# A change to a kernel

A Trainium2 kernel in Tile. Each change is traced through the code before it is run; then its result is given, and at the end why.

## The inputs

From the reference program:

~~~python
kernel_name = 'mk_adj_seq_d2_adj_256_3fcf72'
def setup_inputs(seed: int = 0):
    np.random.seed(seed)
    _w = jnp.asarray
    def _rec_inputs():
        import jax
        import jax.numpy as jnp
        _gk = jax.random.key(seed)
        x = -0.0002928 + 1 * jax.random.normal(jax.random.fold_in(_gk, 1), (16, 1024, 256), jnp.float32)
        _w = (1.0 + jnp.arange(1024, dtype=jnp.float32)) ** -0.5
        _w = _w / _w.mean()
        _pij = jnp.clip(0.0078125 * _w[:, None] * _w[None, :], 0.0, 1.0)
        _a = jax.random.uniform(jax.random.fold_in(_gk, 2), (1024, 1024)) < _pij
        _a = jnp.logical_or(_a, jnp.swapaxes(_a, -1, -2))
        _a = jnp.logical_or(_a, jnp.eye(1024, dtype=bool))
        _af = _a.astype(jnp.float32)
        _af = _af * jax.random.uniform(jax.random.fold_in(_gk, 3), (1024, 1024), jnp.float32, 0.05, 5.41998)
        adj = _af
        return x, adj
    x, adj = _rec_inputs()
    def _L0_gnn_setup():
        import jax, jax.numpy as jnp
        import numpy as np
        B, N, D_IN, D_OUT = (4, 4096, 256, 256)
        key = jax.random.key(seed)
        k1, k2, k3, k4, k5 = jax.random.split(key, 5)
        return {'data': jax.random.normal(k1, (B, N, D_IN), dtype=jnp.float32), 'bias1': jax.random.normal(k2, (N, N), dtype=jnp.float32), 'W1': jax.random.normal(k3, (D_OUT, D_IN), dtype=jnp.float32) * (1.0 / np.sqrt(D_IN)), 'W2': jax.random.normal(k4, (D_OUT,), dtype=jnp.float32) * (1.0 / np.sqrt(D_OUT)), 'b2': jax.random.normal(k5, (1,), dtype=jnp.float32) * 0.01, 'bias2': jnp.zeros((D_OUT,), dtype=jnp.float32)}
    _L0_gnn_all = _L0_gnn_setup()
    _L0_gnn_in = {k: v for k, v in _L0_gnn_all.items() if k in ('W1', 'W2', 'b2', 'bias2', )}
    del _L0_gnn_all
    def _L1_gnn_setup():
        import jax, jax.numpy as jnp
        import numpy as np
        B, C, D = (16, 128, 256)
        key = jax.random.key(seed)
        ks = jax.random.split(key, 12)
        s = 0.05
        return {'h_t': jax.random.normal(ks[0], (B, C, D), jnp.float32), 'A_a': jax.random.normal(ks[1], (C, C), jnp.float32) * s, 'A_m': jax.random.normal(ks[2], (C, C), jnp.float32) * s, 'W1': jax.random.normal(ks[3], (2 * D, D), jnp.float32) * s, 'b1': jax.random.normal(ks[4], (D,), jnp.float32) * s, 'W2': jax.random.normal(ks[5], (D, 1), jnp.float32) * s, 'b2': jax.random.normal(ks[6], (1,), jnp.float32) * s, 'Wa': jax.random.normal(ks[7], (D, D), jnp.float32) * s, 'ba': jax.random.normal(ks[8], (D,), jnp.float32) * s, 'Wm': jax.random.normal(ks[9], (D, D), jnp.float32) * s, 'bm': jax.random.normal(ks[10], (D,), jnp.float32) * s, 'beta1': jnp.float32(1.0), 'beta2': jnp.float32(1.0), 'beta3': jnp.float32(1.0)}
    _L1_gnn_all = _L1_gnn_setup()
    _L1_gnn_in = {k: v for k, v in _L1_gnn_all.items() if k in ('W1', 'b1', 'W2', 'b2', 'Wa', 'ba', 'Wm', 'bm', 'beta1', 'beta2', 'beta3', )}
    del _L1_gnn_all
    return {
        "x": x,
        "adj": adj,
        "L0_gnn_W1": _L0_gnn_in["W1"],
        "L0_gnn_W2": _L0_gnn_in["W2"],
        "L0_gnn_b2": _L0_gnn_in["b2"],
        "L0_gnn_bias2": _L0_gnn_in["bias2"],
        "L1_gnn_W1": _L1_gnn_in["W1"],
        "L1_gnn_b1": _L1_gnn_in["b1"],
        "L1_gnn_W2": _L1_gnn_in["W2"],
        "L1_gnn_b2": _L1_gnn_in["b2"],
        "L1_gnn_Wa": _L1_gnn_in["Wa"],
        "L1_gnn_ba": _L1_gnn_in["ba"],
        "L1_gnn_Wm": _L1_gnn_in["Wm"],
        "L1_gnn_bm": _L1_gnn_in["bm"],
        "L1_gnn_beta1": _L1_gnn_in["beta1"],
        "L1_gnn_beta2": _L1_gnn_in["beta2"],
        "L1_gnn_beta3": _L1_gnn_in["beta3"],
    }
~~~

## The kernel

This version passes the check below. Parts that the changes do not touch are left out, as marked.

~~~python
from contextlib import ExitStack
import concourse.bass as bass
import concourse.tile as tile
from concourse import mybir
from concourse.masks import make_identity
from concourse._compat import with_exitstack
F32 = mybir.dt.float32
AF = mybir.ActivationFunctionType
ALU = mybir.AluOpType
AX = mybir.AxisListType
PSUM = bass.MemoryType.PSUM
P = 128
BANK = 512
GRP = 32
# ... lines 15 to 21 stand in the diff
WIDTHS = (8,) * 13 + (7, 6, 5, 4, 3, 3, 2, 1)
TILES = len(WIDTHS)
SLOTS = [(t, s) for t, width in enumerate(WIDTHS) for s in range(width)]
# ... lines 25 to 31 stand in the diff
def dense_layers(
    ctx: ExitStack,
    tc: tile.TileContext,
# ... lines 35 to 38 left out
    g0_b2: bass.AP,
    g0_bias2: bass.AP,
# ... lines 41 to 52 left out
):
    nc = tc.nc
    B, N, D = x.shape
    C = N // P
    H = D // P
    V = N // BANK
    const = ctx.enter_context(tc.tile_pool(name="const", bufs=1))
    xpool = ctx.enter_context(tc.tile_pool(name="xpool", bufs=1))
    ppool = ctx.enter_context(tc.tile_pool(name="ppool", bufs=4, space=PSUM))
    ident = const.tile([P, P], F32, name="ident")
# ... lines 63 to 71 left out
    def rows(src, name):
        t = const.tile([P, src.shape[0]], F32, name=name)
        nc.gpsimd.dma_start(out=t, in_=src.partition_broadcast(P))
        return t
    w2_bc = rows(g0_W2, "w2_bc")
    b2_0 = rows(g0_b2, "b2_0")
    bias2_bc = rows(g0_bias2, "bias2_bc")
# ... lines 79 to 82 left out
    wuv = const.tile([P, 2 * H, D], F32, name="wuv")
    nc.sync.dma_start(out=wuv, in_=g1_W1.rearrange("(h p) k -> p h k", p=P))
    wa = const.tile([P, H, D], F32, name="wa")
    nc.sync.dma_start(out=wa, in_=g1_Wa.rearrange("(h p) e -> p h e", p=P))
    wm = const.tile([P, H, D], F32, name="wm")
# ... lines 88 to 95 left out
    b2_1 = rows(g1_b2, "b2_1")
    be1 = rows(beta1, "be1")
    be2 = rows(beta2, "be2")
    be3 = rows(beta3, "be3")
    bz = rows(g1_ba, "ba_bc")
    bm_bc = rows(g1_bm, "bm_bc")
# ... lines 102 to 105 left out
    w1T = const.tile([P, H, D], F32, name="w1T")
    for i in range(H):
        pt = ppool.tile([P, BANK], F32, tag="ps", name="pt")
# ... lines 109 to 111 left out
    work = ctx.enter_context(tc.tile_pool(name="work", bufs=1))
# ... lines 113 to 120 left out
    def transposed(src, name, tag):
        t = work.tile([P, H, N], F32, name=name, tag=tag)
        per = BANK // P
        for h in range(H):
            for g in range(C // per):
                pt = ppool.tile([P, BANK], F32, tag="ps", name="pt")
# ... lines 127 to 134 left out
    def batch(b, following):
        xT = transposed(x_sb, "xT", "t0")
# ... lines 137 to 141 left out
        feats = work.tile([P, C, D], F32, name="feats", tag="t2")
        f1 = work.tile([P, C], F32, name="f1")
        for c in range(C):
            pf = ppool.tile([P, BANK], F32, tag="ps", name="pf")
# ... lines 146 to 159 left out
        frow = work.tile([P, N], F32, name="frow")
        per = BANK // P
        for g in range(V):
            pr = ppool.tile([P, BANK], F32, tag="ps", name="pr")
# ... lines 164 to 171 left out
        for c in range(C):
# ... lines 173 to 183 left out
            for g in range(V):
                pt = ppool.tile([P, BANK], F32, tag="ps", name="pt")
# ... lines 186 to 199 left out
        hT = transposed(hn, "hT", "t0")
        pu = work.tile([P, H, N], F32, name="pu")
        pw = work.tile([P, H, N], F32, name="pw")
# ... lines 203 to 219 left out
        mT = work.tile([P, H, N], F32, name="mT")
# ... lines 221 to 300 left out
        self.now = 0.0
    def at(self, time, emit):
        self.entries.append((time, len(self.entries), emit))
    def matmuls(self, columns, emit):
        self.at(self.now, emit)
        self.now += columns * 4 / 2400
        return self.now
# ... lines 308 to 333 left out
):
    nc = tc.nc
    B, N, D = x.shape
    C = N // P
    H = D // P
    NG = B // G
    I32 = mybir.dt.int32
    const = ctx.enter_context(tc.tile_pool(name="const", bufs=1))
    dram = ctx.enter_context(tc.tile_pool(name="dram", bufs=1, space=bass.MemoryType.DRAM))
    p1 = ctx.enter_context(tc.tile_pool(name="p1", bufs=4, space=PSUM))
    p2 = ctx.enter_context(tc.tile_pool(name="p2", bufs=2, space=PSUM))
    ctx.enter_context(tc.manual_schedule())
    ident = const.tile([P, P], F32, name="ident")
    make_identity(nc, ident)
    adj_sb = const.tile([P, C, N], F32, name="adj_sb")
    adj_view = adj.rearrange("(c p) n -> p c n", p=P)
# ... lines 350 to 356 stand in the diff
    keep = list_stack.enter_context(tc.tile_pool(name="lists", bufs=1, side="right"))
# ... lines 358 to 364 stand in the diff
    def rows(src, name, pool=const):
# ... lines 366 to 377 stand in the diff
    nc.scalar.dma_start(out=b1_k, in_=g1_b1.rearrange("(h p) -> p h", p=P))
    uv_in = keep.tile([P, 2, H, D], F32, name="uv_in")
    for i in range(2):
        nc.scalar.dma_start(
            out=uv_in[:, i],
# ... lines 383 to 412 stand in the diff
            nc.tensor.transpose(pt[:, o * P : (o + 1) * P], w1_in[:, o, i * P : (i + 1) * P], ident)
        nc.vector.tensor_copy(w1T[:, i, :D], pt[:, :D])
# ... lines 415 to 428 stand in the diff
        out=upper,
        in_=upper,
# ... lines 431 to 436 left out
    ones = const.tile([P, P], F32, name="ones")
    nc.gpsimd.memset(ones, 1.0)
# ... lines 439 to 460 stand in the diff
        nc.vector.tensor_tensor(total, signs[:, H : H + 1], signs[:, H + 1 : H + 2], ALU.add)
        nc.vector.tensor_scalar(many[:, 0:1], total, float(HALF - 1), None, ALU.is_gt)
        nc.vector.tensor_scalar(many[:, 1:2], total, float(D - HALF), None, ALU.is_lt)
        below = keep.tile([P, H], F32, name="below")
        nc.vector.tensor_tensor(below, number, rank, ALU.subtract)
        nc.vector.tensor_scalar(below, below, float(HALF), None, ALU.add)
        place = keep.tile([P, H], F32, name="place")
# ... lines 468 to 475 stand in the diff
                across,
                place[:, h : h + 1],
                w2_k[:, h : h + 1],
                ALU.is_equal,
                ALU.mult,
            )
            nc.vector.tensor_scalar(
                to_place[:, 1, h, :], to_place[:, 0, h, :], -1.0, None, ALU.mult
# ... lines 484 to 511 stand in the diff
                pw[:, :R],
                lhsT=b1_rep[:, k, :],
                rhs=to_place[:, 0, k, :],
# ... lines 515 to 517 left out
        nc.vector.tensor_copy(bu, pw[:, :R])
        nc.vector.memset(bu[:, HALF - 1 : HALF], -BIG)
    table_d = dram.tile([TILES * P, W + 1], F32, name="table_d")
    sa_d = [dram.tile([N * N, G], F32, name=f"sa_d{i}") for i in range(NG)]
# ... lines 522 to 525 left out
    hT_d = {b: dram.tile([P, H * N], F32, name=f"hT_d{b}") for b in LATER}
# ... lines 527 to 537 left out
    def edges():
# ... lines 539 to 550 left out
        at = keep.tile([P, lists, most], I32, name="at")
        recs = [keep.tile([P, r, W + 1], F32, name=f"rec{n}") for n, r in enumerate(ROUNDS)]
        def prepare():
# ... lines 554 to 556 left out
            for q in range(SEGS):
                part = slice(q * HUB, (q + 1) * HUB)
                nc.gpsimd.iota(
                    rev_h[part],
                    [[-P, C], [-1, HUB]],
                    base=N - HUB * q,
# ... lines 563 to 569 stand in the diff
            for to, pattern, first in (
                (rev, [[-1, N]], N),
# ... lines 572 to 574 left out
            ):
                nc.gpsimd.iota(
                    to,
                    pattern,
                    base=first,
# ... lines 580 to 596 left out
        def counted(n):
            seen = keys.tile([P, N], F32, name="key", tag="key")
            src = hub if n == 0 else adj_sb[:, n - 1, :]
# ... lines 600 to 610 left out
        def placed():
            small = [P, lists, most]
            wide = [P, W - 1, lists]
# ... lines 614 to 619 left out
            nc.vector.tensor_reduce(full, reach, AX.X, ALU.add)
            rest = keep.tile([P, lists], F32, name="rest")
            nc.vector.scalar_tensor_tensor(rest, full, -float(W), count, ALU.mult, ALU.add)
            nc.vector.tensor_tensor(
                pieces[:, 1:, :],
                rest.unsqueeze(1).to_broadcast(wide),
                kinds.unsqueeze(2).to_broadcast(wide),
                ALU.is_equal,
# ... lines 628 to 636 stand in the diff
            while s < K:
                wider = keep.tile([P, K], F32, name=f"total{s}")
                nc.vector.tensor_copy(wider[:, :s], total[:, :s])
                nc.vector.tensor_tensor(
                    wider[:, s:], total[:, s:], total[:, : K - s], ALU.add
                )
                total, s = wider, 2 * s
            begin = keep.tile([P, W, lists], F32, name="begin")
            start = begin.rearrange("p k l -> p (k l)")
# ... lines 646 to 649 left out
            end = keep.tile([P, lists], F32, name="end")
# ... lines 651 to 662 left out
            nc.vector.tensor_tensor(where, where, whole, ALU.add)
            nc.vector.tensor_scalar(at, where, skip, None, ALU.add)
            over = keep.tile([P, lists], F32, name="over")
            nc.vector.tensor_tensor(over, count, listable, ALU.is_gt)
            more = keep.tile([P, W], F32, name="more")
            nc.vector.tensor_tensor(
                more, total.rearrange("p (k l) -> p k l", l=lists)[:, :, lists - 1], room, ALU.is_gt
            )
            worst = keep.tile([P, 3], F32, name="worst")
            nc.vector.tensor_reduce(worst[:, 0:1], over, AX.X, ALU.max)
# ... lines 673 to 681 stand in the diff
            if n == 0:
                key = key[:, : N // SEGS]
                nc.vector.scalar_tensor_tensor(key, hub, 0.0, rev_h, ALU.not_equal, ALU.mult)
            else:
                nc.vector.scalar_tensor_tensor(
                    key, adj_sb[:, n - 1, :], 0.0, rev, ALU.not_equal, ALU.mult
# ... lines 688 to 709 left out
        def decode():
# ... lines 711 to 718 left out
            nc.vector.scalar_tensor_tensor(
                flat,
                tab[:, :, W].unsqueeze(2).to_broadcast([P, TILES, W]),
                float(N),
                v,
                ALU.mult,
                ALU.add,
            )
            none = keep.tile([P, TILES, W], F32, name="none")
            nc.vector.tensor_scalar(none, key, 0.0, float(2 * N * N), ALU.is_equal, ALU.mult)
# ... lines 729 to 738 stand in the diff
            for r in range(ROUNDS[n]):
                time += 4.4
# ... lines 741 to 747 stand in the diff
        for q in range(C):
            nc.tensor.transpose(
                pt[:, q * P : (q + 1) * P], held[b][:, q, h * P : (h + 1) * P], ident
            )
    def keep_turned(b, h):
        if h == 0:
            st["xT"] = work.tile([P, H, N], F32, name="xT")
            nc.scalar.copy(st["xT"][:, h, :], st.pop(("turn", b, h)))
        else:
            nc.vector.tensor_copy(st["xT"][:, h, :], st.pop(("turn", b, h)))
    def add_bias(b):
        nc.vector.tensor_tensor(
            held[b], held[b], bias2_bc.unsqueeze(1).to_broadcast([P, C, D]), ALU.add
# ... lines 761 to 781 stand in the diff
            c = 2 * c2 + i
            for h in range(H):
                nc.tensor.matmul(
                    pf[:, i, : D + 1],
                    lhsT=st["xT"][:, h, c * P : (c + 1) * P],
                    rhs=w1T[:, h, :],
                    start=(h == 0),
                    stop=(h == H - 1),
                )
# ... lines 791 to 803 stand in the diff
            nc.scalar.activation(
                feats[:, c, :D], pf[:, i, :D], AF.Copy, scale=feats[:, c, D : D + 1]
            )
        if c2 == C // 2 - 1:
            nc.vector.tensor_tensor(f_most, f_most, f99, ALU.max)
            nc.vector.tensor_tensor(f_least, f_least, f99, ALU.min)
# ... lines 810 to 816 stand in the diff
        top = st["top", b, c] = two.tile([P, 1], F32, name="top")
        nc.vector.tensor_tensor_reduce(
            e, e, adj_sb[:, c, :], -1.0, BIG, ALU.add, ALU.min, accum_out=top
        )
    def exponentials(b, c):
        e = st["e", b, c]
        nc.scalar.activation(e, e, AF.Exp, bias=st.pop(("top", b, c)), scale=-1.0)
    def turn_e(b, c):
        e = st.pop(("e", b, c))
        pt = st["pt", b, c] = p2.tile([P, 2 * BANK], F32, tag="p2", name="pt2")
# ... lines 827 to 842 left out
    def keep_h(b, c):
# ... lines 844 to 847 left out
        nc.vector.scalar_tensor_tensor(hn, pv[:, :D], inv, hn, ALU.mult, ALU.add)
    def turn_h(b, i):
        ph = st["ph"] = p1.tile([P, H, 2 * P], F32, tag="p1", name="ph")
        for h in range(H):
            for k in range(2):
                nc.tensor.transpose(
                    ph[:, h, k * P : (k + 1) * P],
                    held[b][:, 2 * i + k, h * P : (h + 1) * P],
                    ident,
                )
# ... lines 858 to 864 stand in the diff
        pp = st["pp", side, k] = p1.tile([P, BANK], F32, tag="p1", name=f"pp{side}")
        for h in range(H):
            nc.tensor.matmul(
                pp[:, :R],
                lhsT=st["hTi", b, i][:, h, k * P : (k + 1) * P],
                rhs=wuv[:, side, h, :],
                start=(h == 0),
                stop=(h == H - 1),
            )
    def keep_end(b, i, side, k):
        if k == 0:
            st["end", side] = two.tile([P, 2, R], F32, name=f"end{side}")
        e, pp = st["end", side], st.pop(("pp", side, k))
        if side == 0:
            nc.vector.tensor_tensor(e[:, k, :], pp[:, :R], bu, ALU.add)
        else:
            nc.scalar.copy(e[:, k, :], pp[:, :R])
        if k == 1:
            g, j = divmod(b, G)
            rows = slice(2 * i * P, (2 * i + 2) * P)
            nc.sync.dma_start(
                out=(pu_d, pw_d)[side][g][rows, j * R : (j + 1) * R].rearrange(
                    "(c p) k -> p c k", p=P
                ),
                in_=e,
            )
# ... lines 891 to 911 left out
    def put_off(b):
        nc.sync.dma_start(out=h_d[b], in_=held[b].rearrange("p c d -> p (c d)"))
        for half in range(2):
            nc.sync.dma_start(
                out=hT_d[b].rearrange("p (h n) -> p h n", h=H)[
                    :, :, half * BANK : (half + 1) * BANK
                ],
# ... lines 919 to 936 stand in the diff
        for c in range(C):
            nc.tensor.matmul(
                pm,
                lhsT=held[b][:, c, h * P : (h + 1) * P],
                rhs=adj_sb[:, c, span],
                start=(c == 0),
                stop=(c == C - 1),
# ... lines 944 to 950 stand in the diff
    def product(b, i):
        pz = st["pz", i] = p1.tile([P, 2, D], F32, tag="p1", name="pz")
        for k in range(2):
            at = (2 * i + k) * P % BANK
            for h in range(H):
                nc.tensor.matmul(
                    pz[:, k, :],
                    lhsT=st["mT"][:, h, at : at + P],
                    rhs=wm[:, h, :],
                    start=(h == 0),
                    stop=(h == H - 1),
# ... lines 962 to 968 stand in the diff
        nc.sync.dma_start(
            out=zb_d[g][2 * i * P : (2 * i + 2) * P, j * D : (j + 1) * D].rearrange(
                "(c p) k -> p c k", p=P
            ),
            in_=zb,
# ... lines 974 to 980 stand in the diff
        if s == 0:
            gu = st["gu", t] = pools["gath"].tile([P, G * R], F32, name="gu", bufs=4)
# ... lines 983 to 988 left out
        gv = st["gv", k] = pools["gath"].tile([P, G * R], F32, name="gv", bufs=GV)
# ... lines 990 to 1034 left out
    def scores(g, start, pace, on_vector):
        for k in range(len(SLOTS)):
            time = start + k * pace
            def first(k=k):
# ... lines 1039 to 1112 left out
    def add_bz(g, vc):
        zg = st["zg", g, vc]
        nc.vector.tensor_tensor(zg, zg, bz.unsqueeze(1).to_broadcast([P, G, D]), ALU.add)
    def store_z(g, vc):
        zg = st.pop(("zg", g, vc))
        nc.vector.tensor_tensor(zg, zg, st["pzg", g, vc], ALU.add)
        nc.sync.dma_start(
            out=out[g * G : (g + 1) * G, vc * P : (vc + 1) * P, :].rearrange("b p k -> p b k"),
            in_=zg,
        )
    def clear(g, k):
# ... lines 1124 to 1137 stand in the diff
    def before(b, c, time):
        times.at(time, lambda: logits(b, c))
        times.at(time + 1.4, lambda: add_adj(b, c))
        times.at(time + 4.5, lambda: exponentials(b, c))
    def transposes(b, c):
        end = times.matmuls(C * P, lambda: turn_e(b, c))
        times.at(end + 0.3, lambda: keep_eT(b, c))
    def attention(b, c):
        end = times.matmuls(C * (D + 1), lambda: attend(b, c))
        times.at(end + 0.6, lambda: keep_h(b, c))
# ... lines 1148 to 1163 stand in the diff
            times.at(time + 0.3, lambda i=i: keep_product(b, i))
# ... lines 1165 to 1254 stand in the diff
            times.at(45.0 + 310.0 * n / (NG * pieces), lambda g=g, k=k: clear(g, k))
    times.at(max(made, started[0] - 30.0), list_stack.close)
    times.at(
        max(made, started[0] - 29.0),
        lambda: pools.update(gath=ctx.enter_context(tc.tile_pool(name="gath", bufs=1))),
# ... lines 1260 to 1262 left out
    def check():
# ... lines 1264 to 1266 left out
        pe = p1.tile([P, BANK], F32, tag="p1", name="pe")
        for i in range(2):
            nc.tensor.matmul(
                pe[0:1, i * P : (i + 1) * P],
                lhsT=ends_f[:, i : i + 1],
                rhs=ident,
                start=True,
                stop=True,
            )
# ... lines 1276 to 1307 stand in the diff
        end_of = times.matmuls(2 * C * D, lambda p=(g, vc, half): gather(*p))
        if half == 0:
            times.at(when[i] + 0.05, lambda g=g, vc=vc: st.update({("pzg", g, vc): st["pzg"]}))
# ... lines 1311 to 1334 stand in the diff
def tile_graph_layers(ctx: ExitStack, tc: tile.TileContext, *args):
    nc = tc.nc
    I32 = mybir.dt.int32
    hold = ctx.enter_context(tc.tile_pool(name="hold", bufs=1))
# ... lines 1339 to 1385 left out
~~~

## The check

Each version is built for the chip and then run in the instruction-level simulator with its race detector on. The run must end, and the outputs must be finite and agree with the reference within bounds. A version can fail by a data race, a semaphore race, a deadlock, NaN or inf, wrong values, a read of memory that it has not written, or a refusal by the build. The simulator fills memory that was never written with NaN and refuses most reads of bytes that still belong to an earlier tile. Tile gives a tile its slot at its first write; tiles of one tag take their slots in the order in which the code first writes them, while other ready work may be reordered; a deadlock over slots is found when the kernel is built.

## Change 1, to the kernel above

~~~diff
--- before.py
+++ after.py
@@ -15,7 +15,7 @@
 SLOPE = 0.01
 NEG = -1.0
 BIG = 3.0e38
-SPAN = 5000.0
+SPAN = 2500.0
 GV = 8
 G = 4
 W = 8
@@ -25,7 +25,7 @@
 HUB = 32
 SEGS = P // HUB
 ROUNDS = (11, 10, 6, 5, 4, 4, 4, 4, 4)
-LATER = (0, 1, 2, 3)
+LATER = (0, 1, 2, 3, 14)
 HALF = 136
 R = 2 * HALF
 @with_exitstack
@@ -350,7 +350,7 @@
     x_view = x.rearrange("b (c p) d -> b p c d", p=P)
     first_stack = ExitStack()
     first = first_stack.enter_context(tc.tile_pool(name="first", bufs=1, side="right"))
-    xs = first_stack.enter_context(tc.tile_pool(name="xs", bufs=2, side="right"))
+    dense = ctx.enter_context(tc.tile_pool(name="dense", bufs=1))
     work = first_stack.enter_context(tc.tile_pool(name="work", bufs=1, side="right"))
     two = first_stack.enter_context(tc.tile_pool(name="two", bufs=2, side="right"))
     list_stack = ExitStack()
@@ -358,7 +358,7 @@
     keys = list_stack.enter_context(tc.tile_pool(name="keys", bufs=2, side="right"))
     held = {}
     def load_x(b):
-        held[b] = xs.tile([P, C, D], F32, name="xh")
+        held[b] = dense.tile([P, C, D], F32, name="xh", bufs=2)
         nc.sync.dma_start(out=held[b], in_=x_view[b])
     w1_in = keep.tile([P, H, D], F32, name="w1_in")
     nc.sync.dma_start(out=w1_in, in_=g0_W1.rearrange("(h p) i -> p h i", p=P))
@@ -366,12 +366,13 @@
         t = pool.tile([P, src.shape[0]], F32, name=name)
         nc.scalar.dma_start(out=t, in_=src.partition_broadcast(P))
         return t
-    b2_0 = rows(g0_b2, "b2_0")
     load_x(0)
     for c in range(C):
         nc.sync.dma_start(out=adj_sb[:, c, :], in_=adj_view[:, c, :])
     w2_col0 = const.tile([P, H, 1], F32, name="w2_col0")
     nc.scalar.dma_start(out=w2_col0, in_=g0_W2.rearrange("(h p o) -> p h o", p=P, o=1))
+    b2_0 = rows(g0_b2, "b2_0")
+    bias2_bc = rows(g0_bias2, "bias2_bc", first)
     w2_k = keep.tile([P, H], F32, name="w2_k")
     nc.scalar.dma_start(out=w2_k, in_=g1_W2.rearrange("(h p) o -> p (h o)", p=P))
     b1_k = keep.tile([P, H], F32, name="b1_k")
@@ -383,30 +384,34 @@
             in_=g1_W1[i * D : (i + 1) * D].rearrange("(h p) k -> p h k", p=P),
         )
     wa = first.tile([P, H, D], F32, name="wa")
-    nc.scalar.dma_start(out=wa, in_=g1_Wa.rearrange("(h p) e -> p h e", p=P))
     wm = const.tile([P, H, D], F32, name="wm")
-    nc.scalar.dma_start(out=wm, in_=g1_Wm.rearrange("(h p) e -> p h e", p=P))
-    bias2_bc = rows(g0_bias2, "bias2_bc", first)
-    b2_1 = rows(g1_b2, "b2_1")
-    be1 = rows(beta1, "be1")
-    be2 = rows(beta2, "be2")
-    be3 = rows(beta3, "be3")
-    bz = rows(g1_ba, "ba_bc")
-    bm_bc = rows(g1_bm, "bm_bc", keep)
-    nc.vector.tensor_scalar(bm_bc, bm_bc, be3, None, ALU.mult)
-    nc.vector.scalar_tensor_tensor(bz, bz, be2, bm_bc, ALU.mult, ALU.add)
-    nc.vector.tensor_scalar(wa, wa, be2, 0.5, ALU.mult, ALU.mult)
-    nc.vector.tensor_scalar(wm, wm, be3, None, ALU.mult)
     b2_h = const.tile([P, 1], F32, name="b2_h")
-    nc.vector.tensor_scalar(b2_h, b2_1, 0.5, None, ALU.mult)
-    b2_s = const.tile([P, 1], F32, name="b2_s")
-    nc.vector.tensor_scalar(b2_s, b2_0, SLOPE, None, ALU.mult)
-    w2_rep = keep.tile([P, H, P], F32, name="w2_rep")
-    nc.vector.memset(w2_rep, 1.0)
-    for o in range(H):
-        nc.vector.tensor_scalar(w2_rep[:, o, :], w2_rep[:, o, :], w2_col0[:, o, :], None, ALU.mult)
+    be1 = const.tile([P, 1], F32, name="be1")
+    bz = const.tile([P, D], F32, name="ba_bc")
+    bm_bc = keep.tile([P, D], F32, name="bm_bc")
+    be2 = keep.tile([P, 1], F32, name="be2")
+    be3 = keep.tile([P, 1], F32, name="be3")
+    def load_second():
+        nc.gpsimd.dma_start(out=wa, in_=g1_Wa.rearrange("(h p) e -> p h e", p=P))
+        nc.gpsimd.dma_start(out=wm, in_=g1_Wm.rearrange("(h p) e -> p h e", p=P))
+        for to, src in (
+            (b2_h, g1_b2),
+            (be1, beta1),
+            (be2, beta2),
+            (be3, beta3),
+            (bz, g1_ba),
+            (bm_bc, g1_bm),
+        ):
+            nc.gpsimd.dma_start(out=to, in_=src.partition_broadcast(P))
+    def scale_second():
+        nc.vector.tensor_scalar(bm_bc, bm_bc, be3, None, ALU.mult)
+        nc.vector.scalar_tensor_tensor(bz, bz, be2, bm_bc, ALU.mult, ALU.add)
+        nc.vector.tensor_scalar(wa, wa, be2, 0.5, ALU.mult, ALU.mult)
+        nc.vector.tensor_scalar(wm, wm, be3, None, ALU.mult)
+        nc.vector.tensor_scalar(b2_h, b2_h, 0.5, None, ALU.mult)
+    warm = const.tile([P, 1], F32, name="warm")
+    nc.scalar.copy(warm, ident[:, 0:1])
     w1T = first.tile([P, H, D + 1], F32, name="w1T")
-    wrow = first.tile([P, H, P], F32, name="wrow")
     for i in range(H):
         pt = p1.tile([P, BANK], F32, tag="p1", name="pt")
         for o in range(H):
@@ -415,14 +420,15 @@
         pw = p1.tile([P, BANK], F32, tag="p1", name="pw")
         for o in range(H):
             nc.tensor.matmul(
-                pw[:, :P],
+                pw[:, :1],
                 lhsT=w1_in[:, o, i * P : (i + 1) * P],
-                rhs=w2_rep[:, o, :],
+                rhs=w2_col0[:, o, :],
                 start=(o == 0),
                 stop=(o == H - 1),
             )
-        nc.vector.tensor_copy(wrow[:, i, :], pw[:, :P])
-        nc.vector.tensor_copy(w1T[:, i, D : D + 1], pw[:, :1])
+        nc.vector.tensor_scalar(w1T[:, i, D : D + 1], pw[:, :1], 1.0 - SLOPE, None, ALU.mult)
+    b2_s = const.tile([P, 1], F32, name="b2_s")
+    nc.vector.tensor_scalar(b2_s, b2_0, 2.0 - 2.0 * SLOPE, None, ALU.mult)
     upper = const.tile([P, P], F32, name="upper")
     nc.gpsimd.memset(upper, 1.0)
     nc.gpsimd.affine_select(
@@ -439,22 +445,26 @@
     many = const.tile([P, 2], F32, name="many")
     wuv = first.tile([P, 2, H, R], F32, name="wuv")
     bu = first.tile([P, R], F32, name="bu")
-    def sorted_columns():
-        number = keep.tile([P, H], F32, name="number")
+    number = keep.tile([P, H], F32, name="number")
+    across = keep.tile([P, R], F32, name="across")
+    up = keep.tile([P, H], F32, name="up")
+    signs = keep.tile([P, 2 * H], F32, name="signs")
+    to_place = keep.tile([P, 2, H, R], F32, name="to_place")
+    b1_rep = keep.tile([P, H, P], F32, name="b1_rep")
+    def number_columns():
         nc.gpsimd.iota(
             number, [[P, H]], base=0, channel_multiplier=1, allow_small_or_imprecise_dtypes=True
         )
-        across = keep.tile([P, R], F32, name="across")
         nc.gpsimd.iota(
             across, [[1, R]], base=0, channel_multiplier=0, allow_small_or_imprecise_dtypes=True
         )
-        up = keep.tile([P, H], F32, name="up")
+    def rank_columns():
         nc.vector.tensor_scalar(up, w2_k, 0.0, None, ALU.is_ge)
         ps = p1.tile([P, BANK], F32, tag="p1", name="ps")
         nc.tensor.matmul(ps[:, 0:H], lhsT=upper, rhs=up, start=True, stop=True)
         nc.tensor.matmul(ps[:, H : 2 * H], lhsT=ones, rhs=up, start=True, stop=True)
-        signs = keep.tile([P, 2 * H], F32, name="signs")
         nc.vector.tensor_copy(signs, ps[:, : 2 * H])
+    def place_columns():
         rank = signs[:, 0:H]
         nc.vector.tensor_tensor(rank[:, 1:2], rank[:, 1:2], signs[:, H : H + 1], ALU.add)
         total = keep.tile([P, 1], F32, name="total")
@@ -468,8 +478,6 @@
         nc.vector.tensor_tensor(place, rank, below, ALU.subtract)
         nc.vector.tensor_tensor(place, place, up, ALU.mult)
         nc.vector.tensor_tensor(place, place, below, ALU.add)
-        to_place = keep.tile([P, 2, H, R], F32, name="to_place")
-        b1_rep = keep.tile([P, H, P], F32, name="b1_rep")
         for h in range(H):
             nc.vector.tensor_scalar(
                 to_place[:, 0, h, :],
@@ -484,28 +492,33 @@
             )
             nc.vector.tensor_copy(to_place[:, 1, h, HALF - 1 : HALF], w2_k[:, h : h + 1])
             nc.vector.tensor_scalar(b1_rep[:, h, :], ones, b1_k[:, h : h + 1], None, ALU.mult)
-        for i in range(2):
-            turned_w = keep.tile([P, H, D], F32, name=f"turned{i}")
-            pt = p2.tile([P, 2 * BANK], F32, tag="p2", name="pt2")
-            for k in range(H):
-                for h in range(H):
-                    nc.tensor.transpose(
-                        pt[:, (k * H + h) * P : (k * H + h + 1) * P],
-                        uv_in[:, i, h, k * P : (k + 1) * P],
-                        ident,
-                    )
-            nc.scalar.copy(turned_w.rearrange("p h d -> p (h d)"), pt[:, : H * D])
+    turned_w = {}
+    def turn_columns(i):
+        pt = turned_w["pt", i] = p2.tile([P, 2 * BANK], F32, tag="p2", name="pt2")
+        for k in range(H):
             for h in range(H):
-                pw = p1.tile([P, BANK], F32, tag="p1", name="pw")
-                for k in range(H):
-                    nc.tensor.matmul(
-                        pw[:, :R],
-                        lhsT=turned_w[:, k, h * P : (h + 1) * P],
-                        rhs=to_place[:, i, k, :],
-                        start=(k == 0),
-                        stop=(k == H - 1),
-                    )
-                nc.scalar.copy(wuv[:, i, h, :], pw[:, :R])
+                nc.tensor.transpose(
+                    pt[:, (k * H + h) * P : (k * H + h + 1) * P],
+                    uv_in[:, i, h, k * P : (k + 1) * P],
+                    ident,
+                )
+    def keep_columns(i):
+        turned_w[i] = keep.tile([P, H, D], F32, name=f"turned{i}")
+        nc.scalar.copy(
+            turned_w[i].rearrange("p h d -> p (h d)"), turned_w["pt", i][:, : H * D]
+        )
+    def sort_columns(i, h):
+        pw = p1.tile([P, BANK], F32, tag="p1", name="pw")
+        for k in range(H):
+            nc.tensor.matmul(
+                pw[:, :R],
+                lhsT=turned_w[i][:, k, h * P : (h + 1) * P],
+                rhs=to_place[:, i, k, :],
+                start=(k == 0),
+                stop=(k == H - 1),
+            )
+        nc.scalar.copy(wuv[:, i, h, :], pw[:, :R])
+    def sort_bias():
         pw = p1.tile([P, BANK], F32, tag="p1", name="pw")
         for k in range(H):
             nc.tensor.matmul(
@@ -563,7 +576,7 @@
                     channel_multiplier=0,
                     allow_small_or_imprecise_dtypes=True,
                 )
-                nc.scalar.dma_start(
+                nc.gpsimd.dma_start(
                     out=hub[part].rearrange("p (j i) -> p j i", i=HUB),
                     in_=adj[:HUB].rearrange("u (j q i) -> u q j i", q=SEGS, i=HUB)[:, q],
                 )
@@ -628,9 +641,11 @@
             )
             K = W * lists
             flat = pieces.rearrange("p k l -> p (k l)")
+            yield
             pc = p1.tile([P, BANK], F32, tag="p1", name="pc")
             nc.tensor.matmul(pc[:, 0:K], lhsT=upper, rhs=flat, start=True, stop=True)
             nc.tensor.matmul(pc[:, K : 2 * K], lhsT=ones, rhs=flat, start=True, stop=True)
+            yield
             total = keep.tile([P, K], F32, name="total0")
             nc.vector.tensor_copy(total, pc[:, K : 2 * K])
             s = 1
@@ -673,9 +688,11 @@
             nc.vector.tensor_reduce(worst[:, 1:2], more, AX.X, ALU.max)
             nc.vector.tensor_reduce(worst[:, 2:3], many, AX.X, ALU.max)
             nc.vector.tensor_reduce(over[:, 0:1], worst, AX.X, ALU.max)
+            yield
             pl = p1.tile([P, BANK], F32, tag="p1", name="pl")
             nc.tensor.matmul(pl[:, :1], lhsT=ones, rhs=over[:, 0:1], start=True, stop=True)
             nc.vector.tensor_scalar(bad, pl[:, :1], 0.0, None, ALU.is_gt)
+            yield
         key_of = {}
         def keyed(n):
             key = keys.tile([P, N], F32, name="key", tag="key")
@@ -729,10 +746,14 @@
             nc.vector.tensor_tensor(flat, flat, none, ALU.add)
             nc.vector.tensor_copy(idx_s, flat)
         prepare()
-        sorted_columns()
+        number_columns()
+        load_second()
+        times.at(48.0, scale_second)
         for n in range(lists):
             times.at(36.0 + 1.2 * n, lambda n=n: counted(n))
-        times.at(50.0, placed)
+        steps = placed()
+        for time in (50.0, 52.5, 53.0, 72.0):
+            times.at(time, lambda: next(steps))
         time = 66.0
         for n in range(lists):
             times.at(time, lambda n=n: keyed(n))
@@ -741,7 +762,7 @@
                 times.at(time, lambda n=n, r=r: listed(n, r))
         times.at(time + 5.0, decode)
         return time + 6.0
-    pools = {"dense": work}
+    pools = {}
     st = {}
     def turn(b, h):
         pt = st["turn", b, h] = p2.tile([P, 2 * BANK], F32, tag="p2", name="pt2")
@@ -761,21 +782,15 @@
         )
     def rows_of_f(b):
         pr = st["pr"] = p2.tile([P, 2 * BANK], F32, tag="p2", name="pr")
-        for k in range(2):
-            for h in range(H):
-                nc.tensor.matmul(
-                    pr[:, k * BANK : (k + 1) * BANK],
-                    lhsT=wrow[:, h, :],
-                    rhs=st["xT"][:, h, k * BANK : (k + 1) * BANK],
-                    start=(h == 0),
-                    stop=(h == H - 1),
-                )
+        for c in range(C):
+            nc.tensor.transpose(
+                pr[:, c * P : (c + 1) * P],
+                st["f99"][:, c : c + 1].to_broadcast([P, P]),
+                ident,
+            )
     def keep_f(b):
-        frow = st["frow"] = work.tile([P, N], F32, name="frow")
-        nc.scalar.activation(frow, st.pop("pr"), AF.Identity, bias=b2_0)
-        gb = st["gb"] = work.tile([P, 1], F32, name="gb")
-        nc.vector.tensor_reduce(gb, frow, AX.X, ALU.max)
-        nc.vector.tensor_scalar(gb, gb, -SLOPE, b2_s, ALU.mult, ALU.add)
+        st["frow"] = work.tile([P, N], F32, name="frow")
+        nc.scalar.activation(st["frow"], st.pop("pr"), AF.Identity, bias=b2_s)
     def features(b, c2):
         pf = st["pf", c2] = p2.tile([P, 2, BANK], F32, tag="p2", name="pf")
         for i in range(2):
@@ -791,13 +806,16 @@
     def keep_features(b, c2):
         if c2 == 0:
             st["feats", b] = two.tile([P, C, D + 1], F32, name="feats")
-            st["f99"] = work.tile([P, C], F32, name="f99")
+            st["f99"] = two.tile([P, C], F32, name="f99")
         feats, f99, pf = st["feats", b], st["f99"], st.pop(("pf", c2))
         nc.vector.tensor_scalar(
-            f99[:, 2 * c2 : 2 * c2 + 2], pf[:, :, D], b2_0, 1.0 - SLOPE, ALU.add, ALU.mult
+            f99[:, 2 * c2 : 2 * c2 + 2], pf[:, :, D], -2.0 * SPAN, 2.0 * SPAN, ALU.max, ALU.min
         )
         nc.scalar.activation(
-            feats[:, 2 * c2 : 2 * c2 + 2, D], pf[:, :, D], AF.Exp, bias=st["gb"], scale=SLOPE
+            feats[:, 2 * c2 : 2 * c2 + 2, D],
+            f99[:, 2 * c2 : 2 * c2 + 2],
+            AF.Exp,
+            scale=SLOPE / (1.0 - SLOPE),
         )
         for i in range(2):
             c = 2 * c2 + i
@@ -810,7 +828,7 @@
     def logits(b, c):
         e = st["e", b, c] = two.tile([P, N], F32, name="e", bufs=3)
         nc.scalar.activation(
-            e, st["frow"], AF.Relu, bias=st["f99"][:, c : c + 1], scale=1.0 - SLOPE
+            e, st["frow"], AF.Relu, bias=st["f99"][:, c : c + 1], scale=1.0
         )
     def add_adj(b, c):
         e = st["e", b, c]
@@ -858,7 +876,7 @@
     def keep_hT(b, i):
         half, at = divmod(2 * i * P, BANK)
         if at == 0:
-            st["hT", b, half] = work.tile([P, H, BANK], F32, name=f"hT{half}")
+            st["hT", b, half] = dense.tile([P, H, BANK], F32, name=f"hT{half}")
         st["hTi", b, i] = st["hT", b, half][:, :, at : at + 2 * P]
         nc.scalar.copy(st["hTi", b, i], st.pop("ph"))
     def end(b, i, side, k):
@@ -919,18 +937,14 @@
                 in_=st["hT", b, half],
             )
     def take_up(b):
-        held[b] = pools["late"].tile([P, C, D], F32, name="h_again", bufs=1)
+        held[b] = dense.tile([P, C, D], F32, name="xh", bufs=2)
         nc.sync.dma_start(out=held[b].rearrange("p c d -> p (c d)"), in_=h_d[b])
-        for half in range(2):
-            st["hT", b, half] = pools["late"].tile(
-                [P, H, BANK], F32, name=f"hT_again{half}", bufs=1
-            )
-            nc.sync.dma_start(
-                out=st["hT", b, half],
-                in_=hT_d[b].rearrange("p (h n) -> p h n", h=H)[
-                    :, :, half * BANK : (half + 1) * BANK
-                ],
-            )
+    def take_up_hT(b, half):
+        st["hT", b, half] = dense.tile([P, H, BANK], F32, name=f"hT{half}")
+        nc.sync.dma_start(
+            out=st["hT", b, half],
+            in_=hT_d[b].rearrange("p (h n) -> p h n", h=H)[:, :, half * BANK : (half + 1) * BANK],
+        )
     def message(b, half, h):
         span = slice(half * BANK, (half + 1) * BANK)
         pm = st["pm", h] = p1.tile([P, BANK], F32, tag="p1", name="pm")
@@ -944,7 +958,7 @@
             )
     def keep_message(b, half, h):
         if h == 0:
-            st["mT"] = pools["dense"].tile([P, H, BANK], F32, name="mT", bufs=1)
+            st["mT"] = dense.tile([P, H, BANK], F32, name="mT")
         nc.vector.tensor_tensor(
             st["mT"][:, h, :], st.pop(("pm", h)), st["hT", b, half][:, h, :], ALU.mult
         )
@@ -962,7 +976,7 @@
                 )
     def keep_product(b, i):
         g, j = divmod(b, G)
-        zb = pools["dense"].tile([P, 2, D], F32, name="zb", bufs=2)
+        zb = dense.tile([P, 2, D], F32, name="zb", bufs=2)
         nc.vector.scalar_tensor_tensor(
             zb, held[b][:, 2 * i : 2 * i + 2, :], be1, st.pop(("pz", i)), ALU.mult, ALU.add
         )
@@ -974,7 +988,7 @@
         )
     PARTS = [16, 32, 48, 64, 80, 96, 112, 124, 131, len(SLOTS)]
     AHEAD = 6
-    SA = 4
+    SA = 3
     late = []
     def fetch(g, k):
         t, s = SLOTS[k]
@@ -1124,14 +1138,16 @@
         flat = sa_d[g].rearrange("n g -> (n g)").rearrange("(k p z) -> k p z", p=P, z=1024)
         nc.sync.dma_start(out=flat[k], in_=zero)
     pieces = N * N * G // (P * 1024)
-    def begin(b):
-        end = times.matmuls(1024, lambda: turn(b, 0))
-        times.at(end + 0.3, lambda: keep_turned(b, 0))
-        end = times.matmuls(1024, lambda: turn(b, 1))
-        times.at(end + 0.3, lambda: keep_turned(b, 1))
+    def begin(b, h):
+        end = times.matmuls(1024, lambda: turn(b, h))
+        times.at(end + 0.3, lambda: keep_turned(b, h))
+        if h:
+            times.at(end + 1.5, lambda: add_bias(b))
     def begin_f(b):
-        end = times.matmuls(4 * BANK, lambda: rows_of_f(b))
-        times.at(end + 0.3, lambda: keep_f(b))
+        end = times.matmuls(1024, lambda: rows_of_f(b))
+        times.at(end + 0.1, lambda: keep_f(b))
+        for c in range(3):
+            before(b, c, end + 1.5 + 2.5 * c)
     def begin_features(b, c2):
         end = times.matmuls(4 * (D + 1), lambda: features(b, c2))
         times.at(end + 0.3, lambda: keep_features(b, c2))
@@ -1148,16 +1164,22 @@
     def turned_ends(b, i):
         end = times.matmuls(4 * P, lambda: turn_h(b, i))
         times.at(end + 0.3, lambda: keep_hT(b, i))
-    def both_ends(b, i):
-        for side in range(2):
-            for k in range(2):
-                time = times.matmuls(2 * R, lambda side=side, k=k: end(b, i, side, k))
-                times.at(time + 0.3, lambda side=side, k=k: keep_end(b, i, side, k))
+    def half_end(b, i, side, k):
+        time = times.matmuls(2 * R, lambda: end(b, i, side, k))
+        times.at(time + 0.3, lambda: keep_end(b, i, side, k))
+    def one_end(b, i, side):
+        for k in range(2):
+            half_end(b, i, side, k)
+    def weigh_ends(b, i):
         time = times.matmuls(4 * D, lambda: weighed(b, i))
         times.at(time + 0.3, lambda: keep_weighed(b, i))
-    def messages(b, half, h):
+    def both_ends(b, i):
+        one_end(b, i, 0)
+        one_end(b, i, 1)
+        weigh_ends(b, i)
+    def messages(b, half, h, delay=0.3):
         time = times.matmuls(C * BANK, lambda: message(b, half, h))
-        times.at(time + 0.3, lambda: keep_message(b, half, h))
+        times.at(time + delay, lambda: keep_message(b, half, h))
     def products(b, *ids):
         for i in ids:
             time = times.matmuls(4 * D, lambda i=i: product(b, i))
@@ -1165,90 +1187,109 @@
         return time + 1.0
     times = Timetable()
     made = edges()
-    times.now = 14.0
-    begin(0)
-    times.at(times.now + 3.0, lambda: add_bias(0))
-    times.now += 2.0
-    begin_f(0)
+    times.at(9.0, rank_columns)
+    times.now = 11.0
+    begin(0, 0)
+    begin(0, 1)
+    times.now += 1.5
     for c2 in range(C // 2):
         begin_features(0, c2)
-    for c in range(3):
-        before(0, c, times.now + 3.0 * c)
-    times.now += 8.0
+    times.now += 1.0
+    begin_f(0)
+    times.at(times.now + 9.0, place_columns)
+    for i in range(2):
+        end_of = times.matmuls(512, lambda i=i: turn_columns(i))
+        times.at(end_of + 0.3, lambda i=i: keep_columns(i))
+    times.now += 6.0
     started = []
     for b in range(B):
-        dense = b > 0 and b - 1 not in LATER
+        at_once = b > 0 and b - 1 not in LATER
+        more = b + 1 < B
         if b:
+            weigh_ends(b - 1, 2)
             turned_ends(b - 1, 3)
-        transposes(b, 0)
+            half_end(b - 1, 2, 1, 1)
+        if at_once:
+            messages(b - 1, 0, 0)
+            transposes(b, 0)
+            before(b, 3, times.now)
         if b:
-            both_ends(b - 1, 3)
+            one_end(b - 1, 3, 0)
+            one_end(b - 1, 3, 1)
+        if not at_once:
+            transposes(b, 0)
+            before(b, 3, times.now)
+        if b:
+            weigh_ends(b - 1, 3)
             if b - 1 in LATER:
                 times.at(times.now, lambda b=b: put_off(b - 1))
             if b % G == 0:
                 started.append(times.now + 16.0)
-        before(b, 3, times.now)
         transposes(b, 1)
-        if dense:
-            messages(b - 1, 0, 0)
+        before(b, 4, times.now)
+        if at_once:
+            messages(b - 1, 0, 1)
         attention(b, 0)
-        before(b, 4, times.now)
+        if at_once:
+            products(b - 1, 0, 1)
         transposes(b, 2)
-        if dense:
-            messages(b - 1, 0, 1)
+        before(b, 5, times.now)
         attention(b, 1)
-        before(b, 5, times.now)
+        if b == 0:
+            for i in range(2):
+                for h in range(H):
+                    times.matmuls(2 * R, lambda i=i, h=h: sort_columns(i, h))
+            times.matmuls(2 * R, sort_bias)
+        if at_once:
+            messages(b - 1, 1, 0)
+        if at_once:
+            messages(b - 1, 1, 1)
         transposes(b, 3)
-        if dense:
-            products(b - 1, 0, 1)
+        before(b, 6, times.now)
+        time = products(b - 1, 2, 3) if at_once else times.now
+        if more:
+            times.at(time, lambda b=b: load_x(b + 1))
+        else:
+            times.at(time, lambda: take_up(LATER[0]))
         attention(b, 2)
-        if dense:
-            messages(b - 1, 1, 0)
-        before(b, 6, times.now)
         transposes(b, 4)
-        if dense:
-            messages(b - 1, 1, 1)
+        before(b, 7, times.now)
+        turned_ends(b, 0)
         attention(b, 3)
-        before(b, 7, times.now)
+        both_ends(b, 0)
         transposes(b, 5)
-        time = products(b - 1, 2, 3) if dense else times.now
-        if b + 1 < B:
-            times.at(time, lambda b=b: load_x(b + 1))
-        turned_ends(b, 0)
+        turned_ends(b, 1)
         attention(b, 4)
-        both_ends(b, 0)
+        if more:
+            begin(b + 1, 0)
+        both_ends(b, 1)
+        if more:
+            begin(b + 1, 1)
         transposes(b, 6)
-        turned_ends(b, 1)
         attention(b, 5)
-        both_ends(b, 1)
+        if more:
+            begin_features(b + 1, 0)
         transposes(b, 7)
-        if b + 1 < B:
-            begin(b + 1)
-            times.at(times.now + 3.0, lambda b=b: add_bias(b + 1))
+        attention(b, 6)
         turned_ends(b, 2)
-        attention(b, 6)
-        both_ends(b, 2)
-        if b + 1 < B:
+        if more:
+            begin_features(b + 1, 1)
+            begin_features(b + 1, 2)
+        else:
+            times.now += 1.0
+        one_end(b, 2, 0)
+        if more:
+            begin_features(b + 1, 3)
+        half_end(b, 2, 1, 0)
+        attention(b, 7)
+        if more:
             begin_f(b + 1)
-            begin_features(b + 1, 0)
-            before(b + 1, 0, times.now + 1.5)
-            begin_features(b + 1, 1)
-        attention(b, 7)
-        if b + 1 < B:
-            before(b + 1, 1, times.now + 0.5)
-            begin_features(b + 1, 2)
-            before(b + 1, 2, times.now + 2.5)
-            begin_features(b + 1, 3)
-    times.now += 1.0
+    weigh_ends(B - 1, 2)
     turned_ends(B - 1, 3)
-    times.now += 1.0
+    half_end(B - 1, 2, 1, 1)
+    messages(B - 1, 0, 0)
     both_ends(B - 1, 3)
     started.append(times.now + 16.0)
-    for half in range(2):
-        for h in range(H):
-            messages(B - 1, half, h)
-        times.now += 1.0
-        time = products(B - 1, 2 * half, 2 * half + 1)
     for g in range(NG):
         for k in range(pieces):
             n = g * pieces + k
@@ -1276,32 +1317,37 @@
         wide = work.tile([1, 3], F32, name="wide")
         nc.vector.tensor_reduce(wide[:, 0:1], pe[0:1, :P], AX.X, ALU.max)
         nc.vector.tensor_reduce(wide[:, 1:2], pe[0:1, P : 2 * P], AX.X, ALU.min)
-        nc.vector.tensor_tensor(wide[:, 2:3], wide[:, 0:1], wide[:, 1:2], ALU.subtract)
+        nc.vector.tensor_scalar(wide[:, 1:2], wide[:, 1:2], -1.0, None, ALU.mult)
+        nc.vector.tensor_tensor(wide[:, 2:3], wide[:, 0:1], wide[:, 1:2], ALU.max)
         nc.vector.tensor_scalar(wide[:, 2:3], wide[:, 2:3], SPAN, None, ALU.is_gt)
         far = work.tile([1, 1], I32, name="far")
         nc.vector.tensor_tensor(far, wide[:, 2:3], bad[0:1, :], ALU.max)
         nc.sync.dma_start(out=flag, in_=far)
     def turn_over():
         first_stack.close()
-        pools["late"] = pools["dense"] = ctx.enter_context(
-            tc.tile_pool(name="late", bufs=2, side="right")
-        )
-    times.at(time + 0.5, check)
-    times.at(time + 1.0, turn_over)
+        pools["late"] = ctx.enter_context(tc.tile_pool(name="late", bufs=2, side="right"))
+    lead = times.now + 1.0
+    times.at(lead - 0.5, check)
+    times.at(lead - 0.4, turn_over)
+    messages(B - 1, 0, 1)
+    times.at(times.now + 1.0, lambda: take_up_hT(LATER[0], 0))
+    messages(B - 1, 1, 0, 3.8)
+    products(B - 1, 0, 1)
+    messages(B - 1, 1, 1)
+    times.at(times.now + 1.0, lambda: take_up_hT(LATER[0], 1))
     order = [*range(1, NG - 1), 0, NG - 1]
     halves = [(g, vc, half) for g in order for vc in range(C) for half in range(2)]
     last = halves.index((NG - 1, 0, 0))
-    dense = {}
-    for i, b in enumerate(LATER):
-        at = 8 * i
-        dense[at] = lambda b=b: messages(b, 0, 0)
-        dense[at + 1] = lambda b=b: messages(b, 0, 1)
-        dense[at + 2] = lambda b=b: products(b, 0, 1)
-        dense[at + 3] = lambda b=b: messages(b, 1, 0)
-        dense[at + 4] = lambda b=b: messages(b, 1, 1)
-        dense[at + 5] = lambda b=b: products(b, 2, 3)
-    lead = time + 2.0
-    times.now = lead + 14.0
+    follows = {}
+    starts = (1, 9, 17, 24, 38)
+    for at, b in zip(starts, LATER):
+        follows[at] = lambda b=b: messages(b, 0, 0)
+        follows[at + 1] = lambda b=b: messages(b, 0, 1)
+        follows[at + 2] = lambda b=b: products(b, 0, 1)
+        follows[at + 3] = lambda b=b: messages(b, 1, 0)
+        follows[at + 4] = lambda b=b: messages(b, 1, 1)
+        follows[at + 5] = lambda b=b: products(b, 2, 3)
+    follows[0] = lambda: products(B - 1, 2, 3)
     when = []
     for i, (g, vc, half) in enumerate(halves):
         when.append(times.now)
@@ -1311,24 +1357,31 @@
         else:
             times.at(end_of - 3.0, lambda g=g, vc=vc: add_bz(g, vc))
             times.at(end_of + 0.5, lambda g=g, vc=vc: store_z(g, vc))
-        if i in dense:
-            dense[i]()
+        if i in follows:
+            follows[i]()
     ended = scores(
         NG - 1, started[-1], (when[last] - 30.0 - started[-1]) / len(SLOTS), lambda k: k % 8 == 7
     )
-    for i, b in enumerate(LATER):
-        times.at(lead + 1.0 if i == 0 else when[8 * i - 2] + 2.0, lambda b=b: take_up(b))
+    times.at(when[1] + 1.0, lambda: take_up(LATER[1]))
+    for i, at in enumerate(starts):
+        if i + 2 < len(LATER):
+            times.at(when[at + 6] + 2.0, lambda b=LATER[i + 2]: take_up(b))
+        if i + 1 < len(LATER):
+            for half, k in ((0, 2), (1, 5)):
+                times.at(
+                    when[at + k] + 1.0, lambda b=LATER[i + 1], half=half: take_up_hT(b, half)
+                )
     for n, (g, half) in enumerate((g, half) for g in order for half in range(2)):
-        due = lead + 0.1 * n if n < 3 else when[(n - 3) // 2 * 16 + 14 + (n - 3) % 2] + 0.1
+        due = lead + (0.2, 8.0, 24.0)[n] if n < 3 else when[(n - 3) // 2 * 16 + 14 + (n - 3) % 2] + 0.1
         times.at(due, lambda g=g, half=half: load_ha(g, half))
     for i, (g, vc, half) in enumerate(halves):
-        due = lead + 0.15 + 0.1 * i if i < SA else when[i - SA] + 0.1
+        due = lead + (0.1, 7.9, 16.0)[i] if i < SA else when[i - SA] + 0.1
         if g + 1 == NG:
             due = max(due, ended + 0.1 + 0.01 * i)
         times.at(due, lambda p=(g, vc, half): load_sa(*p))
         times.at(when[i] - 5.0, lambda p=(g, vc, half): weigh_sa(*p))
         if half == 0:
-            due = lead + 0.2 * i + 0.3 if i < 6 else when[i - 4] + 0.7
+            due = when[0] - 12.0 + 2.0 * i if i < 6 else when[i - 4] + 0.7
             times.at(due, lambda g=g, vc=vc: load_zb(g, vc))
     times.run()
 @with_exitstack
~~~

### Trace

1. Hunks in order.
- `SPAN` is halved and `LATER` gains 14.
- `xs` goes and a left-side pool `dense` arrives, with `xh` (2 slots).
- `b2_0` and `bias2_bc` loads move.
- The second layer's loads go to gpsimd DMAs in `load_second`, scaled in `scale_second`.
- `wrow` and `w2_rep` go; column D of `w1T` is scaled by 0.99; `b2_s` is redefined.
- `sorted_columns` splits into seven pieces.
- `placed` becomes a generator.
- `rows_of_f` becomes eight transposes of `f99`; `keep_f`, `keep_features` and `logits` follow.
- `hT0`, `hT1`, `mT` and `zb` move to `dense`; `take_up` splits.
- `SA` goes from 4 to 3. The batch loop, tail and `check` are reordered.

2. Arithmetic. Before: `0.99*(f_j+b2) + 0.99*(f_i+b2)`. Now `f99 = 0.99*f`, and `frow` is the other node's `f99` plus `b2_0*(2.0 - 2.0*SLOPE)`, so the sum is `0.99*(f_i+f_j) + 1.98*b2`. These are equal. The weight was `exp(0.01*f + gb)`; now it is `exp(f99*0.01/0.99) = exp(0.01*f)`. The dropped factor is common to all nodes, and column D carries it into both numerator and normaliser (`inv`). The clamp at ±5000 bounds the exponent to about ±50, so there is no overflow. `check` flags max(max, -min) above 2500, inside the clamp. The values agree.

3. `rows_of_f`: `st["f99"][:, c : c + 1].to_broadcast([P, P])` transposed gives `pr[p, c*128+q] = f99[q,c]` on every p. It is an fp32 SBUF operand with a zero element step on the free dimension; 128 columns at c*128 put four in each bank, none crossing. A transpose overwrites, so clearing the bits does no harm. Are all eight columns written? `begin_features(b+1,3)` precedes `half_end`, `attention` and `begin_f`. For batch 0, `times.now += 1.0` exceeds the 0.3 delay of `keep_features`. Yes.

4. Does batch b+1 replace `st["f99"]` or `st["frow"]` before batch b's logits? `before(b, 7, ...)` is placed after `transposes(b, 4)`. `begin_features(b+1,0)` comes after `attention(b,5)`, and `begin_f` after `attention(b,7)`. No.

5. Are exponentials emitted before `turn_e`? Count from the end of `begin_f` (1024 columns take 1.7). Exponentials 0, 1, 2 fall at 6.0, 8.5, 11.0. Batch 0: turns at 1.7+6.0=7.7, 9.4 and 14.5. A batch after a LATER one: 1.7+0.85+0.9+3.6=7.1, then 10.5, 15.6. With messages at once they are later. e(3) is written only after `transposes(b,0)`, so three slots suffice. `top` has two slots: add_adj(c+2) is at 6.4 from c's start and exponentials(c) at 4.5. Closed.

6. PSUM `p2`, two slots. Adjacent features start at 0, 1.7, 3.4; the first evacuation is emitted at 2.0, before the third. `pr` is read 0.1 after its end; turn_columns(0) starts at that end and turn_columns(1) 0.85 later. `begin(b+1,1)` then `transposes(b,6)` occupy two. No cycle.

7. Sorted columns. For batch 0: `times.now = 11.0`, two turns to 14.4, 15.9 after the gap, features to 22.8, `begin_f` 23.8 to 25.5. `place_columns` runs at 34.5 on `signs` from 9.0 and `number`/`across` from `number_columns`. `sort_columns` comes after `attention(0,1)`, near 45. `turned_w` is filled near 27. Does `placed` read `many` too early? Its reader is in the third step, at 53.0, after 34.5. Four `next` calls meet four yields, so no StopIteration. `pc` is held only from 52.5 to 53.0 among four `p1` slots.

8. `load_second` writes `wa`, `wm`, `b2_h`, `be1`, `be2`, `be3`, `bz`, `bm_bc` by SWDGE; dtypes match, so no cast. `scale_second` at 48.0 orders `bm_bc`, then `bz`, before `be2`/`be3` lose their pool at `list_stack.close`, which is after `made`. First use of `wa` is `weigh_ends` in `both_ends(0,0)`, past 60. If a left-out line of `edge_layers` still names `b2_1` it would fail; none of its printed lines does after the change.

9. `xh`, two slots. `load_x(b+1)` replaces `held[b-1]`. At once: it is issued at `products` end+1.0, while `keep_product` is at +0.3. For LATER batches, `put_off(b-1)` is emitted earlier, after `weigh_ends(b-1,3)`. At b=15, `take_up(0)` replaces batch 14, already put off. `take_up(LATER[1])` at when[1]+1.0 replaces batch 15, whose last `keep_product` from `follows[0]` is at when[1]+0.3. Later ones wait for when[at+6]+2.0. Closed.

10. `hT0`/`hT1`, one slot each. At once: keep_hT(b,0) follows `messages(b-1,0,*)` and keep_hT(b,2) follows `messages(b-1,1,*)`; for b-1 in `LATER`, both follow `put_off(b-1)`. At the tail each `take_up_hT` is 1.0 after the message end, past the last keep at 0.3. In `follows`, half 0 reloads at when[at+2]+1.0 after messages(0,1), half 1 at when[at+5]+1.0 after messages(1,1). Closed.

11. `mT`, one slot. The tail's `messages(B - 1, 1, 0, 3.8)` delays the rewrite: product(0) starts at 0 and product(1) at 1.7, so both read the old `st["mT"]` before 3.8. Message (1,1) starts at 3.4 with `pm` 0 and `pz` 1 alive: three `p1` tiles of four. No deadlock.

12. `keep_end` split: side 1, k=0 of i=2 is in iteration b, k=1 in b+1 before `one_end(b-1,3,1)` replaces `st["end",1]`. `started` is appended after both ends of i=3.

13. Group 0's `load_zb` first comes at when[28]+0.7 for vc 0; batch 3's products(0,1) come at follow 26, products(2,3) at 29, before vc 4 at when[36]. Group 3 loads from when[44]; batch 14 finishes at follow 43, emitted by when[44]+0.3. Every read has its writer first.

14. `SA=3`: load_sa(3) at when[0]+0.1 follows gather(0). weigh_sa(i) at when[i]-5 follows when[i-3]+0.1. when[0] is lead+22.9, so weigh_sa(0) at lead+17.9 follows its load at 0.1. The gather's left-out lines are assumed to use the tile only there.

15. Turn-over is at the end of `both_ends(B-1,3)` +0.6; the last `keep_weighed` is at +0.3 and `check` at +0.5. Later dense tiles lie in `dense`. Stack order holds: lists close before first. Space: `dense` is 32 KiB, replacing xs 16 and work 16; late loses 24 KiB, and one `sa` slot goes. `h_d` is declared in left-out lines; whether it has key 14 is not shown.

16. Forecast: no fault found. The riskiest new access is batch 14's `xh`/`zb_d` path; `starts` 38 with load at when[44]+0.7 closes it. Remaining doubt lies in left-out declarations.

Verdict before the run: it passes the check (chance of passing: 77 in 100).

### Result

The version passed the check. It also gave the right result on a Trainium2 chip.

## Why change 1 passed

A near version read memory that it had not written, or went out of bounds:

~~~text
RuntimeError: Attempt to read data for sbuf tensor mT_13764 (id: 1504) accessed memory that's potentially conflicting with
  - mT_13582 (line 961, id: 1480)
~~~

From that version to this one:

~~~diff
--- before.py
+++ after.py
@@ -1178,7 +1178,7 @@
         one_end(b, i, 1)
         weigh_ends(b, i)
-    def messages(b, half, h):
+    def messages(b, half, h, delay=0.3):
         time = times.matmuls(C * BANK, lambda: message(b, half, h))
-        times.at(time + 0.3, lambda: keep_message(b, half, h))
+        times.at(time + delay, lambda: keep_message(b, half, h))
     def products(b, *ids):
         for i in ids:
@@ -1332,5 +1332,5 @@
     messages(B - 1, 0, 1)
     times.at(times.now + 1.0, lambda: take_up_hT(LATER[0], 0))
-    messages(B - 1, 1, 0)
+    messages(B - 1, 1, 0, 3.8)
     products(B - 1, 0, 1)
     messages(B - 1, 1, 1)
~~~

The easiest place to break was the single-slot `mT` in the tail. `messages(B - 1, 1, 0, 3.8)` runs ahead of `products(B - 1, 0, 1)`, and `keep_message` with `h == 0` rebinds `st["mT"]` to a new tile.

Counted from the end of message (1,0), `product` 0 is emitted at 0 and `product` 1 at 1.71. The keep at 3.8 comes after both, and after `keep_product` 1 at 3.71. Both products therefore name the half-0 tile. Half 1 is complete before `follows[0]` reads it.

The near version kept at 0.3, between the two products. `product` 1 then reads the new tile, of which only `h = 0` has been written, while `h = 1` still holds the old tile's bytes. The message fits: a read of `mT_13764` conflicts with `mT_13582`. It names no reading instruction, so `product` 1 is the likely reader.

In the kernel before the change, 0.3 was safe: the old tail issued `products(B - 1, 2 * half, 2 * half + 1)` before the next half's messages.

The deciding rule is that a product reads whatever `st["mT"]` names when it is emitted (code), and the simulator refuses most reads of bytes that still belong to an earlier tile, here this one (message).

The trace in hindsight. Step 11 decided it: product starts 0 and 1.7, rewrite at 3.8, three of four `p1` tiles; all recount correctly. Step 16 nevertheless ranked the batch 14 path as riskiest; the near version broke at step 11's place.

False in step 5: "add_adj(c+2) is at 6.4 from c's start". That holds for c=0 only; in batch 0, c=2 gives 11.1+1.4-6.5 = 6.0, still past 4.5, so the conclusion stands.

Steps 8, 14 and 15 leaned on left-out lines: other uses of `b2_1`, the `sa` tile's readers, the keys of `h_d`. The pass settles these for this build and run.

To carry over. When a reordering puts a step that rebinds a shared tile name near readers of the old tile, compute the emission times of the rebind and of every such reader, and check that the last reader is emitted first.
